# FFN block: output tiles gated and added in separate steps over four z tiles, vector-engine order rearranged, and the end of the last chunk shortened with per-tile signals

A Trainium2 kernel in raw Bass, reviewed for correctness before it was run.

## The reference

~~~python
import numpy as np
import jax
import jax.numpy as jnp
def _softmax(x, axis=-1):
    return jax.nn.softmax(x, axis=axis)
def _gelu(x):
    return jax.nn.gelu(x, approximate=True)
def _silu(x):
    return jax.nn.silu(x)
def _sigmoid(x):
    return jax.nn.sigmoid(x)
def _layernorm(x, axis=-1, eps=1e-05):
    m = jnp.mean(x, axis=axis, keepdims=True)
    v = jnp.var(x, axis=axis, keepdims=True)
    return (x - m) / jnp.sqrt(v + eps)
def _scatter_add(tgt, idx, src, axis=0):
    return tgt.at[idx].add(src)
def _segment_sum(src, seg, n):
    return jax.ops.segment_sum(src, seg, n)
kernel_name = 'mk_adaln_d1_jaxref_r4_8400cc'
def setup_inputs(seed: int=0):
    np.random.seed(seed)
    _w = jnp.asarray
    def _L0_attn_setup():
        import jax, jax.numpy as jnp
        import numpy as np
        H = 16
        D = 128
        M = 16
        ROPE = 64
        THETA = 10000.0
        WIN = 128
        CAP = 50.0
        G = 4
        HID = 512
        QC = 128
        INTER = 512
        def rope_cache(t):
            inv = 1.0 / THETA ** (jnp.arange(0, ROPE, 2, dtype=jnp.float32) / ROPE)
            ang = jnp.arange(t, dtype=jnp.float32)[:, None] * inv[None, :]
            return (jnp.cos(ang), jnp.sin(ang))
        def apply_partial_rope(x, cos, sin):
            x1 = x[..., :ROPE // 2]
            x2 = x[..., ROPE // 2:ROPE]
            rest = x[..., ROPE:]
            return jnp.concatenate([x1 * cos - x2 * sin, x1 * sin + x2 * cos, rest], axis=-1)
        def rmsnorm(x, w, eps=1e-06):
            return x * jax.lax.rsqrt(jnp.mean(x * x, axis=-1, keepdims=True) + eps) * w
        def attend(scores, mask, sink, v, sub):
            b, h, t, _ = scores.shape
            logits = jnp.where(mask, scores, jnp.float32(-1e+30))
            sink_col = jnp.broadcast_to(sink[None, :, None, None], (b, h, t, 1))
            probs = jax.nn.softmax(jnp.concatenate([logits, sink_col], axis=-1), axis=-1)[..., :-1]
            return jnp.einsum(sub, probs, v)
        key = jax.random.key(seed)
        ks = jax.random.split(key, 12)
        s = 0.02
        return {'h': jax.random.normal(ks[0], (2, 512, HID), dtype=jnp.float32), 'Wq_c': jax.random.normal(ks[1], (HID, QC), dtype=jnp.float32) * s, 'Wq_up': jax.random.normal(ks[2], (QC, H * D), dtype=jnp.float32) * s, 'Wk': jax.random.normal(ks[3], (HID, D), dtype=jnp.float32) * s, 'Wv': jax.random.normal(ks[4], (HID, D), dtype=jnp.float32) * s, 'W_comp': jax.random.normal(ks[5], (M * HID, D), dtype=jnp.float32) * s, 'q_norm_w': jnp.ones((D,), dtype=jnp.float32), 'k_norm_w': jnp.ones((D,), dtype=jnp.float32), 'sink': jnp.zeros((H,), dtype=jnp.float32), 'Wg': jax.random.normal(ks[6], (G, H // G * D, INTER), dtype=jnp.float32) * s, 'Wo': jax.random.normal(ks[7], (G * INTER, HID), dtype=jnp.float32) * s}
    _L0_attn_in = _L0_attn_setup()
    def _L0_ffn_setup():
        import jax, jax.numpy as jnp
        import numpy as np
        DIM = 512
        HID = 1408
        ZERO_POINT = 128.0
        def _qlinear(x, wq, scale):
            W = (wq.astype(jnp.float32) - ZERO_POINT) * scale[:, None]
            return jnp.einsum('bsd,hd->bsh', x, W)
        key = jax.random.key(seed)
        ks = jax.random.split(key, 7)
        B, S = (4, 512)
        sg = jax.random.uniform(ks[1], (HID,)) * (0.02 / np.sqrt(DIM)) + 0.0001
        su = jax.random.uniform(ks[3], (HID,)) * (0.02 / np.sqrt(DIM)) + 0.0001
        sd = jax.random.uniform(ks[5], (DIM,)) * (0.02 / np.sqrt(HID)) + 0.0001
        return {'x': jax.random.normal(ks[0], (B, S, DIM), dtype=jnp.float32), 'wq_gate': jax.random.randint(ks[2], (HID, DIM), 0, 64, dtype=jnp.int32), 's_gate': sg, 'wq_up': jax.random.randint(ks[4], (HID, DIM), 0, 64, dtype=jnp.int32), 's_up': su, 'wq_down': jax.random.randint(ks[6], (DIM, HID), 0, 64, dtype=jnp.int32), 's_down': sd}
    _L0_ffn_in = _L0_ffn_setup()
    _L0_c = _w((lambda *s: np.random.randn(*s).astype(np.float32) * 0.05)(2, 512))
    _L0_wmod = _w((lambda *s: np.random.randn(*s).astype(np.float32) * 0.05)(512, 6 * 512) * 512 ** (-0.5))
    _d = {'L0_attn_h': _L0_attn_in['h'], 'L0_attn_Wq_c': _L0_attn_in['Wq_c'], 'L0_attn_Wq_up': _L0_attn_in['Wq_up'], 'L0_attn_Wk': _L0_attn_in['Wk'], 'L0_attn_Wv': _L0_attn_in['Wv'], 'L0_attn_W_comp': _L0_attn_in['W_comp'], 'L0_attn_q_norm_w': _L0_attn_in['q_norm_w'], 'L0_attn_k_norm_w': _L0_attn_in['k_norm_w'], 'L0_attn_sink': _L0_attn_in['sink'], 'L0_attn_Wg': _L0_attn_in['Wg'], 'L0_attn_Wo': _L0_attn_in['Wo'], 'L0_ffn_wq_gate': _L0_ffn_in['wq_gate'], 'L0_ffn_s_gate': _L0_ffn_in['s_gate'], 'L0_ffn_wq_up': _L0_ffn_in['wq_up'], 'L0_ffn_s_up': _L0_ffn_in['s_up'], 'L0_ffn_wq_down': _L0_ffn_in['wq_down'], 'L0_ffn_s_down': _L0_ffn_in['s_down'], 'L0_c': _L0_c, 'L0_wmod': _L0_wmod}
    _x0 = _d['L0_attn_h']
    _d['L0_attn_h'] = jax.random.normal(jax.random.fold_in(jax.random.key(seed), 1), (2, 1024, 512), dtype=_x0.dtype)
    del _x0
    return _d
def reference(L0_attn_h, L0_attn_Wq_c, L0_attn_Wq_up, L0_attn_Wk, L0_attn_Wv, L0_attn_W_comp, L0_attn_q_norm_w, L0_attn_k_norm_w, L0_attn_sink, L0_attn_Wg, L0_attn_Wo, L0_ffn_wq_gate, L0_ffn_s_gate, L0_ffn_wq_up, L0_ffn_s_up, L0_ffn_wq_down, L0_ffn_s_down, L0_c, L0_wmod):
    def _L0_attn_ref(h, Wq_c, Wq_up, Wk, Wv, W_comp, q_norm_w, k_norm_w, sink, Wg, Wo):
        import jax, jax.numpy as jnp
        import numpy as np
        H = 16
        D = 128
        M = 16
        ROPE = 64
        THETA = 10000.0
        WIN = 128
        CAP = 50.0
        G = 4
        HID = 512
        QC = 128
        INTER = 512
        def rope_cache(t):
            inv = 1.0 / THETA ** (jnp.arange(0, ROPE, 2, dtype=jnp.float32) / ROPE)
            ang = jnp.arange(t, dtype=jnp.float32)[:, None] * inv[None, :]
            return (jnp.cos(ang), jnp.sin(ang))
        def apply_partial_rope(x, cos, sin):
            x1 = x[..., :ROPE // 2]
            x2 = x[..., ROPE // 2:ROPE]
            rest = x[..., ROPE:]
            return jnp.concatenate([x1 * cos - x2 * sin, x1 * sin + x2 * cos, rest], axis=-1)
        def rmsnorm(x, w, eps=1e-06):
            return x * jax.lax.rsqrt(jnp.mean(x * x, axis=-1, keepdims=True) + eps) * w
        def attend(scores, mask, sink, v, sub):
            b, h, t, _ = scores.shape
            logits = jnp.where(mask, scores, jnp.float32(-1e+30))
            sink_col = jnp.broadcast_to(sink[None, :, None, None], (b, h, t, 1))
            probs = jax.nn.softmax(jnp.concatenate([logits, sink_col], axis=-1), axis=-1)[..., :-1]
            return jnp.einsum(sub, probs, v)
        b, t, _ = h.shape
        cos, sin = rope_cache(t)
        q = (h @ Wq_c @ Wq_up).reshape(b, t, H, D).transpose(0, 2, 1, 3)
        q = rmsnorm(apply_partial_rope(q, cos, sin), q_norm_w)
        k_sw = rmsnorm(apply_partial_rope(h @ Wk, cos, sin), k_norm_w)
        v_sw = h @ Wv
        nb = t // M
        ck = rmsnorm(h.reshape(b, nb, M * HID) @ W_comp, k_norm_w)
        scale = 1.0 / jnp.sqrt(jnp.float32(D))
        pos = jnp.arange(t)
        blk_end = jnp.arange(nb) * M + (M - 1)
        valid = blk_end[None, :] < pos[:, None]
        c_scores = jnp.einsum('bhtd,bnd->bhtn', q, ck) * scale
        c_out = attend(c_scores, valid[None, None], sink, ck, 'bhtn,bnd->bhtd')
        sw_scores = jnp.einsum('bhtd,bsd->bhts', q, k_sw) * scale
        sw_scores = CAP * jnp.tanh(sw_scores / CAP)
        sw_mask = (pos[None, :] <= pos[:, None]) & (pos[:, None] - pos[None, :] < WIN)
        sw_out = attend(sw_scores, sw_mask[None, None], sink, v_sw, 'bhts,bsd->bhtd')
        ao = (c_out + sw_out).transpose(0, 2, 1, 3).reshape(b, t, G, H // G * D)
        inter = jnp.einsum('btgf,gfi->btgi', ao, Wg)
        return inter.reshape(b, t, G * INTER) @ Wo
    def _L0_ffn_ref(x, wq_gate, s_gate, wq_up, s_up, wq_down, s_down):
        import jax, jax.numpy as jnp
        import numpy as np
        DIM = 512
        HID = 1408
        ZERO_POINT = 128.0
        def _qlinear(x, wq, scale):
            W = (wq.astype(jnp.float32) - ZERO_POINT) * scale[:, None]
            return jnp.einsum('bsd,hd->bsh', x, W)
        gate = _qlinear(x, wq_gate, s_gate)
        gate = jax.nn.silu(gate)
        up = _qlinear(x, wq_up, s_up)
        return _qlinear(gate * up, wq_down, s_down)
    x = L0_attn_h
    mod = (_silu(L0_c) @ L0_wmod).reshape(L0_c.shape[0], 6, 1, -1)
    sa, ca, ga, sb, cb, gb = (mod[:, 0], mod[:, 1], mod[:, 2], mod[:, 3], mod[:, 4], mod[:, 5])
    ga = (2 * (ga >= 0) - 1) * jnp.maximum(jnp.abs(ga), 0.25)
    gb = (2 * (gb >= 0) - 1) * jnp.maximum(jnp.abs(gb), 0.25)
    h = _layernorm(x, axis=-1) * (1 + ca) + sa
    x = x + ga * _L0_attn_ref(h, L0_attn_Wq_c, L0_attn_Wq_up, L0_attn_Wk, L0_attn_Wv, L0_attn_W_comp, L0_attn_q_norm_w, L0_attn_k_norm_w, L0_attn_sink, L0_attn_Wg, L0_attn_Wo)
    h = _layernorm(x, axis=-1) * (1 + cb) + sb
    x = x + gb * _L0_ffn_ref(h, L0_ffn_wq_gate, L0_ffn_s_gate, L0_ffn_wq_up, L0_ffn_s_up, L0_ffn_wq_down, L0_ffn_s_down)
    return x
_drawn_inputs = setup_inputs
def setup_inputs(seed=0):
    import zlib
    import numpy as np
    out = dict(_drawn_inputs(seed))
    spreads = {'L0_attn_q_norm_w': (1.0, 0.6), 'L0_attn_k_norm_w': (1.0, 0.6), 'L0_attn_sink': (0.0, 2.0)}
    factors = {'L0_attn_Wk': 8.0,
     'L0_attn_Wv': 7.146,
     'L0_ffn_s_gate': 8.0,
     'L0_ffn_s_up': 8.0,
     'L0_ffn_s_down': 8.0}
    for name, (base, spread) in spreads.items():
        noise = np.random.default_rng([zlib.crc32(name.encode()), seed]).standard_normal(out[name].shape)
        drawn = base * np.exp(spread * noise) if base else spread * noise
        out[name] = jnp.asarray(drawn.astype(out[name].dtype))
    for name, factor in factors.items():
        out[name] = (out[name] * factor).astype(out[name].dtype)
    return out
~~~

## The kernel before

This version passed the check below.

Parts that the change does not touch are left out, as marked.

~~~python
from contextlib import ExitStack
import concourse.bass as bass
from concourse import mybir
F32 = mybir.dt.float32
F32R = mybir.dt.float32r
U32 = mybir.dt.uint32
I32 = mybir.dt.int32
ALU = mybir.AluOpType
ACT = mybir.ActivationFunctionType
AX = mybir.AxisListType
P = 128
BATCH, SEQ, C = 2, 1024, 512
KC = C // P
TILES = BATCH * SEQ // P
TPB = SEQ // P
CHUNK = 4
CHUNKS = TILES // CHUNK
W = CHUNK * P
H, D, M = 16, 128, 16
HALF = 32
NB = SEQ // M
HG = 4
GPT = H // HG
GROUPS = TILES * GPT
UNROLL = 2 * GPT
CAP = 50.0
SCALE = float(D) ** -0.5
INTER = 512
HID = 1408
HB = HID // P
EARLY = 5
ZERO_POINT = 128.0
WB = 3 * C
PIECES = 8
PIECE = HB * WB // PIECES
CUTS = 6
EXACT_SQUARES = 4096.0 ** 2
LN_EPS, RMS_EPS = 1e-5, 1e-6
SINK_LIMIT = 88.0
K_LOW, K_UP, K_INSIDE, K_CMASK = 0, P, 2 * P, 3 * P
K_PERSIST = K_CMASK + TPB * NB
K_ROPE = K_PERSIST
K_IDENT = K_ROPE + TPB * P
K_ALL = K_IDENT + P
# ... lines 45 to 49 left out
def build_program(nc, x_in, W_qkv, Wq_up, W_comp, q_w, k_w, sink, W_go,
                  wq_blocks, s_blocks, s_down, cond, wmod, table, out):
    with ExitStack() as whole:
        def sb(scope, name, shape, dt=F32):
            return scope.enter_context(nc.sbuf_tensor(name, shape, dt))
        banks = whole.enter_context(nc.psum_tensor("banks", [P, 8, 512], F32))
        bank = [banks[:, i] for i in range(8)]
        x_mid = nc.dram_tensor("x_mid", [TILES * P, C], F32, kind="Internal").ap()
        dram = lambda name, shape: nc.dram_tensor(name, shape, F32, kind="Internal").ap()
# ... lines 59 to 69 left out
        words_out = whole.enter_context(nc.semaphore("words_out"))
# ... lines 71 to 73 left out
        xs_in = [whole.enter_context(nc.semaphore(f"xs_in{slot}")) for slot in range(2)]
# ... lines 75 to 80 left out
        for name in ("stat", "var", "rs", "z_done", "tr_mm"):
            norm[name] = whole.enter_context(nc.semaphore("g_" + name))
# ... lines 83 to 103 left out
def semaphores(nc, scope, prefix=""):
# ... lines 105 to 109 left out
    def sem(name):
        made.append(nc.alloc_semaphore(prefix + name))
        return made[-1]
    return sem
RING = 8
SPLITS = 4
EARLY_SPLITS = 4
STEPS = 16
KV = 2 * D
# ... lines 119 to 133 left out
def front_block(nc, scope, sb, banks, bank, own, x_tok, W_qkv, W_comp, W_go, Wq_up, q_w, k_w, sink, cond, wmod,
                s_down, table, kons, ident, csil, arena, q_parts, k_parts, v_parts, ck_parts, ckq_parts,
                sinkb, sink_e, fold, ga, wup, modT2, row):
    sem = semaphores(nc, scope)
    STORES = 2 * 16
    (hT, raw_qkv, wqc, wkv, hfull, ksq, kn, rope_all, ropa, ropb, q_out, k_out, v_out, v32, v_less, zeros, comp_raw,
# ... lines 140 to 146 left out
    TWO = 2 * KC * C
# ... lines 148 to 180 left out
    def _(sp):
        def load_x(c):
# ... lines 183 to 185 left out
            for t in range(CHUNK):
                sp.dma_start(xs[:, slot, t], token_rows(x_tok, c * CHUNK + t)).then_inc((x_even, x_odd)[slot], 16)
        def load_comp(m):
            if m >= RING + EARLY_SPLITS:
# ... lines 190 to 234 left out
    def _(act):
# ... lines 236 to 256 left out
        def channels(c, b):
            act.wait_ge(hT_mm, c + 1)
            for k in range(KC):
                if c:
                    act.wait_ge(h_lo, KC * (c - 1) + k + 1)
                for out in (hT[:, 0, k, c * CHUNK:(c + 1) * CHUNK].rearrange("p t n -> p (t n)"), hfull[:, k]):
                    act.activation(out, bank[k][:], ACT.Identity, scale=modT[:, KC + k, b:b + 1],
                                   bias=modT[:, k, b:b + 1]).then_inc(h_hi, 1)
        def query_key_value(c, b):
            act.wait_ge(qc_mm, c + 1)
# ... lines 267 to 278 left out
        def store_query_value(c):
            tiles = slice(c * CHUNK, (c + 1) * CHUNK)
            act.wait_ge(q_lo, c + 1)
            act.dma_start(q_parts[tiles].rearrange("t p a n -> p t a n"), q_out[:].bitcast(F32)).then_inc(stored, 16)
            act.wait_ge(v_dlo, c + 1)
            act.wait_ge(v_lo, c + 1)
# ... lines 285 to 371 left out
    def _(dve):
# ... lines 373 to 375 left out
        def normal(c):
# ... lines 377 to 380 left out
            for t in range(CHUNK):
                dve.bn_stats(stats[:, t], xs[:, slot, t]).then_inc(stats_done, 1)
            for t in range(CHUNK):
                dve.wait_ge(stats_done, CHUNK * c + t + 1)
# ... lines 385 to 387 left out
            for t in range(CHUNK):
                dve.tensor_scalar(xs[:, slot, t], xs[:, slot, t], meanvar[:, t, 0:1], rstd[:, t, 0:1],
                                  ALU.subtract, ALU.mult).then_inc(z_done, 1)
        def channels_low(c):
            for k in range(KC):
                dve.wait_ge(h_hi, 2 * (KC * c + k) + 2)
                at = hT[:, :, k, c * CHUNK:(c + 1) * CHUNK].rearrange("p a t n -> p a (t n)")
                dve.tensor_tensor(at[:, 1], hfull[:, k], at[:, 0].bitcast(F32), ALU.subtract).then_inc(h_lo, 1)
        def query_key_value(c, b):
            dve.wait_ge(q_hi, c + 1)
            dve.tensor_tensor(q_out[:, :, 1], bank[4][:].rearrange("p (t n) -> p t n", t=CHUNK),
                              q_out[:, :, 0].bitcast(F32), ALU.subtract).then_inc(q_lo, 1)
            dve.wait_ge(k_sq, c + 1)
            if c:
                dve.wait_ge(k_rs, 2 * c)
            dve.tensor_reduce(kss[:], ksq[:], AX.X, ALU.add).then_inc(k_sum, 1)
            dve.wait_ge(v_hi, c + 1)
            dve.tensor_tensor(v_out[:, :, 0, 1], v32[:, c * CHUNK + b:(c + 1) * CHUNK + b],
                              v_out[:, :, 0, 0].bitcast(F32), ALU.subtract).then_inc(v_lo, 1)
            dve.wait_ge(k_rs, 2 * (c + 1))
            if c >= 2:
# ... lines 409 to 412 left out
            dve.tensor_tensor(v_out[:, :, 1, 1], v_less[:], v_out[:, :, 1, 0].bitcast(F32),
                              ALU.subtract).then_inc(v_dlo, 1)
        def key(c):
            dve.wait_ge(k_hi, c + 1)
            dve.scalar_tensor_tensor(k_out[:, :, 1], bank[7][:].rearrange("p (t n) -> p t n", t=CHUNK), kqw[:, 0:1],
                                     k_out[:, :, 0].bitcast(F32), ALU.mult, ALU.subtract).then_inc(k_lo, 1)
        dve.wait_ge(zeroed, 3)
        normal(0)
# ... lines 421 to 423 left out
        dve.wait_ge(w_split, 2)
        dve.tensor_tensor(wqc[:, 1], raw_qc, wqc[:, 0].bitcast(F32), ALU.subtract).then_inc(w_split, 1)
        dve.tensor_tensor(wkv[:, 1], raw_kv, wkv[:, 0].bitcast(F32), ALU.subtract).then_inc(w_split, 1)
        dve.wait_ge(small_in, 16 * 4)
        dve.tensor_tensor(kqw[:], kw_col[:], qw_col[:], ALU.mult).then_inc(kqw_done, 1)
# ... lines 429 to 438 left out
        def comp(m):
            dve.wait_ge(comp_hi, m - EARLY_SPLITS + 1)
            dve.tensor_tensor(comp_w[:, m % SPLITS, 1], comp_raw[:, m % RING], comp_w[:, m % SPLITS, 0].bitcast(F32),
                              ALU.subtract).then_inc(comp_lo, 1)
        def go_low(n):
            dve.wait_ge(go_hi, n + 1)
            dve.tensor_tensor(go[:, n % 4, 1], go_raw[:, n % 4], go[:, n % 4, 0].bitcast(F32), ALU.subtract).then_inc(go_lo, 1)
        def fold_low(g):
            for f in range(HG):
                dve.wait_ge(f_hi, HG * g + f + 1)
                dve.tensor_tensor(fold[:, g * HG + f, 1], bank[fold_bank(g) + f][:], fold[:, g * HG + f, 0].bitcast(F32),
                                  ALU.subtract).then_inc(f_lo, 1)
        for m in range(EARLY_SPLITS, M):
            comp(m)
# ... lines 453 to 456 left out
        dve.wait_ge(ck_act, 1)
        dve.tensor_tensor(ck_raw[:], ck_raw[:], bank[0][:, P:2 * P], ALU.add).then_inc(ck_sum, 1)
        dve.wait_ge(ck_pool, 2)
        dve.tensor_scalar(ck_nd[:], bank[1][:, 0:P], cs1[:, 1:2], None, ALU.mult).then_inc(ck_dve, 1)
# ... lines 461 to 463 left out
        dve.scalar_tensor_tensor(ckq[:, :, 1], bank[2][:, 0:P].rearrange("p (b n) -> p b n", b=BATCH), qw_col[:, 0:1],
                                 ckq[:, :, 0].bitcast(F32), ALU.mult, ALU.subtract).then_inc(ckq_lo, 1)
        dve.wait_ge(ck_act, 5)
        dve.tensor_tensor(ck_pad[:, :, 1], bank[3][:, 0:BATCH * P].rearrange("p (b n) -> p b n", b=BATCH),
                          ck_pad[:, :, 0].bitcast(F32), ALU.subtract).then_inc(ck_dve, 1)
        for n in range(4, STEPS):
            go_low(n)
            if n == 4:
                dve.wait_ge(up_hi, 1)
                dve.tensor_tensor(wup[:, 1], raw_up[:], wup[:, 0].bitcast(F32), ALU.subtract).then_inc(up_lo, 1)
            if n % 4 == 0:
                fold_low(n // 4 - 1)
# ... lines 476 to 486 left out
    def _(pool):
        pool.wait_ge(zeroed, 3)
        def inverse_deviation(c):
            pool.wait_ge(var_done, CHUNK * (c + 1))
            if c:
                pool.wait_ge(z_done, CHUNK * c)
            pool.tensor_scalar(rstd[:, :, 0], meanvar[:, :, 1], 1.0, LN_EPS, ALU.mult, ALU.add).then_inc(rstd_done, 1)
            pool.wait_ge(rstd_done, 2 * c + 1)
            pool.tensor_tensor(rstd[:, :, 0], rstd[:, :, 0], minus_half[:], ALU.pow).then_inc(rstd_done, 1)
        def key_value(c, b):
# ... lines 497 to 499 left out
            pool.tensor_tensor(v_less[:], v32[:, c * CHUNK + b + 1:(c + 1) * CHUNK + b + 1],
                               v32[:, c * CHUNK + b:(c + 1) * CHUNK + b], ALU.subtract).then_inc(v_diff, 1)
            pool.wait_ge(k_sum, c + 1)
            if c:
                pool.wait_ge(k_scaled, c)
            pool.tensor_scalar(kr[:], kss[:], 1.0 / D, RMS_EPS, ALU.mult, ALU.add).then_inc(k_rs, 1)
            pool.wait_ge(k_rs, 2 * c + 1)
            pool.tensor_tensor(kr[:], kr[:], minus_half[:], ALU.pow).then_inc(k_rs, 1)
# ... lines 508 to 515 left out
            pool.wait_ge(k_rope1, 3 * c + 3)
            pool.tensor_tensor(x[:, :, 0:2 * HALF], ropa[:], ropb[:], ALU.add).then_inc(k_rope, 1)
        def comp(m):
            pool.wait_ge(comp_in[m], 16)
            pool.tensor_copy(comp_w[:, m, 0], comp_raw[:, m]).then_inc(comp_pool, 1)
            pool.wait_ge(comp_pool, m + 1)
            pool.tensor_tensor(comp_w[:, m, 1], comp_raw[:, m], comp_w[:, m, 0].bitcast(F32), ALU.subtract).then_inc(comp_early, 1)
        inverse_deviation(0)
        for i in range(CHUNKS + 1):
# ... lines 525 to 532 left out
        pool.wait_ge(ck_act, 2)
        pool.tensor_scalar(cs1[:, 1:2], cs1[:, 0:1], 1.0 / D, RMS_EPS, ALU.mult, ALU.add).then_inc(ck_pool, 1)
        pool.wait_ge(ck_pool, 1)
        pool.tensor_tensor(cs1[:, 1:2], cs1[:, 1:2], minus_half[:, 0:1], ALU.pow).then_inc(ck_pool, 1)
    @block.tensor
    def _(pe):
        def transpose(c):
            pe.wait_ge(z_done, CHUNK * (c + 1))
            if c:
                pe.wait_ge(h_hi, 2 * KC * c)
            for k in range(KC):
                for t in range(CHUNK):
                    last = pe.transpose(bank[k][:, t * P:(t + 1) * P], xs[:, c % 2, t, k * P:(k + 1) * P], ident)
            last.then_inc(hT_mm, 1)
        def query_key_value(c):
# ... lines 548 to 551 left out
            for k in range(KC):
                pe.wait_ge(h_lo, KC * c + k + 1)
                for n, (a, b) in enumerate(((0, 0), (0, 1), (1, 0))):
                    last = pe.matmul(bank[4][:], wqc[:, a, k],
# ... lines 556 to 594 left out
        PER = P // M
# ... lines 596 to 670 left out
def gate_steps(dve, bank, sign, mag, gate, step):
    for b in range(BATCH):
        dve.tensor_scalar(sign, bank[b][:], 0.0, 2.0, ALU.is_ge, ALU.mult).then_inc(step, 1)
        dve.tensor_scalar(mag, bank[b][:], -1.0, None, ALU.mult).then_inc(step, 1)
        dve.wait_ge(step, 5 * b + 2)
        dve.tensor_scalar(sign, sign, -1.0, None, ALU.add).then_inc(step, 1)
        dve.scalar_tensor_tensor(mag, bank[b][:], 0.25, mag, ALU.max, ALU.max).then_inc(step, 1)
        dve.wait_ge(step, 5 * b + 4)
        dve.tensor_tensor(gate[:, b], sign, mag, ALU.mult).then_inc(step, 1)
        dve.wait_ge(step, 5 * b + 5)
def attend_block(nc, scope, sb, banks, bank, x_tok, x_mid, q_parts, k_parts, v_parts, ck_parts, ckq_parts, table, kons, ident,
                 low, wup, fold, sinkb, sink_e, ga, wq_blocks, wq_words, words_out, s_blocks, sg, arena, inexact,
                 xs_ffn, xs_in, norm):
    sem = semaphores(nc, scope)
    WG = HG * P
    KEYS = 2 * P + NB
# ... lines 687 to 702 left out
    MASKED, WHOLE = 0, 1
# ... lines 704 to 726 left out
    Q, T, O, Y = bank[0:4]
    S = banks[:, 4:8]
    S_PREV, S_NOW, S_COMP = S[:, :, 0:P], S[:, :, P:2 * P], S[:, :, 2 * P:KEYS]
    BODIES = GROUPS // UNROLL
    FIRST_OF_BATCH = (0, BODIES // BATCH)
    EVERY = tuple(range(BODIES))
    PER = NB // TPB
    DEPTH = 6
    HALF_HEADS = HG // 2
    LENGTH = float(D) ** 0.5
    class At:
# ... lines 738 to 750 left out
        def tiles(self, back=0):
            return self.tile() + (1 - back)
# ... lines 753 to 777 left out
    def _(pe):
# ... lines 779 to 850 left out
        def project_first(g):
            wait(pe, "ao_lo", g.n())
            if g.j == 0:
                wait(pe, "y_st", g.tile())
# ... lines 855 to 929 left out
    def _(dve):
        def out_low(g):
            wait(dve, "ao_hi", g.n())
            dve.tensor_tensor(aoT[:, g.slot, 1], O[:], aoT[:, g.slot, 0].bitcast(F32), ALU.subtract).then_inc(s["ao_lo"], 1)
        def compressed_logits(g):
            wait(dve, "sc_mm", g.n())
            wait(dve, "c_sub", g.n(4))
            at = K_CMASK + (g.tile() % TPB) * NB
            mask = kons[:, at:at + g.blocks].unsqueeze(1).broadcast_to([P, HG, g.blocks])
            dve.scalar_tensor_tensor(logits[:, g.j, :, 0:g.blocks], S_COMP[:, :, 0:g.blocks], LENGTH * SCALE, mask,
                                     ALU.mult, ALU.add).then_inc(s["c_log"], 1)
        def merge(g):
            up = kons[:, K_UP:K_UP + P].bitcast(U32).unsqueeze(1).broadcast_to([P, HG, P])
# ... lines 943 to 947 left out
        def probs_low(g):
            wait(dve, "p_hi", g.n())
            dve.tensor_tensor(pp[:, g.slot, WHOLE, 1], T[:], pp[:, g.slot, WHOLE, 0].bitcast(F32), ALU.subtract
                              ).then_inc(s["p_lo"], 1)
        def compressed_low(g):
            wait(dve, "cT_hi", g.n())
            for half in range(2):
                rows, across = slice(half * NB, (half + 1) * NB), slice((1 - half) * NB, (2 - half) * NB)
                last = dve.tensor_tensor(pcS[across, g.slot, :, half], T[rows, 0:2 * P].rearrange("p (a n) -> p a n", n=P),
                                         pcS[rows, g.slot, :, half].bitcast(F32), ALU.subtract)
            last.then_inc(s["cT_lo"], 1)
        def masked_low(g):
# ... lines 960 to 963 left out
        def query_low(g):
            wait(dve, "qT_hi", g.n())
            dve.tensor_tensor(qT[:, g.slot, 1], T[:], qT[:, g.slot, 0].bitcast(F32), ALU.subtract).then_inc(s["qT_lo"], 1)
        def scale_query(g):
            wait(dve, "q_rs", g.n())
# ... lines 969 to 971 left out
        def compressed_sum(g):
            wait(dve, "c_exp", g.n())
            dve.tensor_reduce(csm[:, g.slot], cs[:, g.slot], AX.X, ALU.add).then_inc(s["c_sum"], 1)
            wait(dve, "c_sum", g.n())
            wait(dve, "c_nrm", g.n(2))
            dve.reciprocal(crs[:, g.slot], csm[:, g.slot]).then_inc(s["c_rec"], 1)
        def window_sum(g):
            wait(dve, "exped", g.n())
            if g.starts_batch:
                inside = kons[:, K_INSIDE:K_INSIDE + P].unsqueeze(1).broadcast_to([P, HG, P])
                dve.tensor_tensor(prob[:, g.j, :, 0:P], prob[:, g.j, :, 0:P], inside, ALU.mult).then_inc(s["w_masked"], 1)
                wait(dve, "w_masked", g.c + 1 + GPT * FIRST_OF_BATCH.index(g.m))
            dve.tensor_reduce(ws[:, g.slot], prob[:, g.j], AX.X, ALU.add).then_inc(s["w_sum"], 1)
            wait(dve, "w_sum", g.n())
            wait(dve, "p_nrm", g.n(2))
            wait(dve, "p_nrm3", g.n(2))
            dve.reciprocal(wr[:, g.slot], ws[:, g.slot]).then_inc(s["w_rec"], 1)
        def tile_out(g):
            if g.j == GPT - 1:
                wait(dve, "wp_mm", g.n())
                wait(dve, "x_done", g.tile())
                dve.tensor_tensor(y_t[:], Y[:], ga[:, bass.ds(g.tile() // TPB, 1), :].rearrange("p b c -> p (b c)"),
# ... lines 994 to 1009 left out
        def first_normal():
            dve.wait_ge(norm["rs"], 2)
            for t in range(CHUNK):
                dve.tensor_scalar(norm["z"][:, t], xs_ffn[:, 0, t], norm["meanvar"][:, t, 0:1], norm["rstd"][:, t:t + 1],
                                  ALU.subtract, ALU.mult).then_inc(norm["z_done"], 1)
        steps(dve, (4, out_low), (5, tile_out), (3, probs_low), (2, compressed_logits), (2, merge), (3, masked_low),
              (3, compressed_low), (2, compressed_max), (2, window_sum), (0, scale_query), (1, query_low), (2, compressed_sum),
# ... lines 1017 to 1021 left out
        wait(dve, "flagged", 2)
        dve.tensor_scalar(flag[:, 1:2], flag[:, 0:1], -1.0, 1.0, ALU.mult, ALU.add).then_inc(s["flagged"], 1)
        wait(dve, "flag_mm", 1)
        dve.tensor_copy(inexact[:], Q[:, 0:1])
    @block.gpsimd
    def _(pool):
# ... lines 1028 to 1032 left out
        def square_sum(g):
            wait(pool, "q_sq", g.n())
            wait(pool, "q_sc", g.n(2))
            pool.tensor_tensor(rq[:, g.slot], ss[:, g.slot], epsilon[:], ALU.add).then_inc(s["q_ms"], 1)
        def rsqrt(g):
            wait(pool, "q_ms", g.n())
            pool.tensor_tensor(rq[:, g.slot], rq[:, g.slot], exponent[:], ALU.pow).then_inc(s["q_rs"], 1)
        def compressed_less_max(g):
# ... lines 1041 to 1043 left out
            pool.tensor_tensor(cs[:, g.slot], logits[:, g.j], cmx[:, g.slot].unsqueeze(2).broadcast_to([P, HG, NB + 1]),
                               ALU.subtract).then_inc(s["c_sub"], 1)
        def rotate(g):
            wait(pool, "q_sc", g.n())
# ... lines 1048 to 1056 left out
            wait(pool, "q_r1", g.n(per=3))
            pool.tensor_tensor(x[:, :, 0:2 * HALF], x[:, :, 0:2 * HALF], ropb[:], ALU.add).then_inc(s["q_rope"], 1)
        def compressed_over_sum(g):
            wait(pool, "c_rec", g.n())
# ... lines 1061 to 1069 left out
        def add_tile(g):
            if g.j == GPT - 1:
                slot = g.tile_slot
                wait(pool, "y_st", g.tiles())
                wait(pool, f"x_in{slot}", g.loaded())
                pool.tensor_tensor(x_t[:, slot], x_t[:, slot], y_t[:], ALU.add).then_inc(s["x_done"], 1)
        wait(pool, "consts", 7)
        def first_deviation():
            pool.wait_ge(norm["var"], CHUNK)
            pool.tensor_scalar(norm["rstd"][:], norm["meanvar"][:, :, 1], 1.0, LN_EPS, ALU.mult, ALU.add).then_inc(norm["rs"], 1)
            pool.wait_ge(norm["rs"], 1)
            pool.tensor_tensor(norm["rstd"][:], norm["rstd"][:], norm["minus_half"][:], ALU.pow).then_inc(norm["rs"], 1)
# ... lines 1082 to 1084 left out
    def _(sp):
# ... lines 1086 to 1111 left out
            sp.dma_start(x_t[:, slot], token_rows(x_tok, t)).then_inc(s[f"x_in{slot}"], 16)
        for t in range(4):
            if t == 3:
                store(0, 0, 0)
                load_x(2, 0)
            load(t, t % 2)
            if t < 2:
                load_x(t, t)
            if t == 1:
                sp.dma_start(sg[:], s_blocks).then_inc(s["small_in"], 16)
        with sp.Fori(2, TILES // 2) as n:
            for slot in range(2):
                t = 2 * n + slot
                store(2 * n + (slot - 3), 1 - slot, n + (slot - 3) // 2)
                load_x(2 * n + (slot - 1), 1 - slot)
                load(t, slot)
        load_ffn_chunk(sp, x_mid, xs_ffn, xs_in, 0)
        for t in range(TILES - 3, TILES):
            store(t, t % 2, t // 2)
            if t == TILES - 3:
                load_x(TILES - 1, (TILES - 1) % 2)
        sp.wait_ge(s["w_squared"], PIECES * CUTS)
        load_ffn_chunk(sp, x_mid, xs_ffn, xs_in, 1)
        sp.wait_ge(s["small_in"], 16)
def load_ffn_chunk(sp, x_mid, xs, x_in, c):
    sp.dma_start(xs[:, c % 2], x_mid[c * W:(c + 1) * W, :].rearrange("(t p) c -> p t c", p=P)).then_inc(x_in[c % 2], 16)
def ffn_block(nc, scope, sb, bank, x_mid, out_tok, ident, arena, xs, x_in, wq_words, words_out, sg, row, modT, inexact,
              norm):
    sem = semaphores(nc, scope, "g_")
    w_hi = sb(scope, "w_hi", [P, HB, WB], F32R)
    w_lo = sb(scope, "w_lo", [P, HB, WB], F32R)
    parts = (w_hi, w_lo)
    XS = 2 * CHUNK * C
    gu = arena[:, XS:XS + 2 * W].rearrange("p (s w) -> p s w", s=2)
    z, stats, meanvar, rstd, minus_half = (norm[n] for n in ("z", "stats", "meanvar", "rstd", "minus_half"))
    stat, var, rs, z_done, tr_mm = (norm[n] for n in ("stat", "var", "rs", "z_done", "tr_mm"))
    scaled = z[:, 0]
    hfull = sb(scope, "hfull2", [P, W])
    hT = sb(scope, "hT2", [P, 2, 2, KC, W], F32R)
    gus = sb(scope, "gus", [P, 2, 2, W], F32R)
    x_out = [sem("x_out0"), sem("x_out1")]
    hi_done, lo_done = sem("hi_done"), sem("lo_done")
    w_in = [sem(f"w_in{h}") for h in range(HB)]
    h_hi, h_lo, gu_mm, silued, gued, gu_hi, gu_lo, dn_mm, y1, y2, y_pool = map(sem, (
        "h_hi h_lo gu_mm silued gued gu_hi gu_lo dn_mm y1 y2 y_pool".split()))
    POOL_TILES = 2
    block = scope.enter_context(nc.Block())
    Y, GU = bank[0:4], bank[4:8]
    AHEAD = HB - KC
    LAST = (CHUNKS - 1) % 2
    def channel_bank(c, k):
        return GU[k] if c == 0 else GU[2 * ((HB * (c - 1) + AHEAD + k) % 2)]
    @block.sync
    def _(sp):
        sp.wait_ge(words_out, 16 * PIECES)
        for h in range(HB):
            sp.dma_start(w_lo[:, h].bitcast(F32), wq_words[:, h * WB:(h + 1) * WB]).then_inc(w_in[h], 16)
        for c in range(2, CHUNKS):
            slot = c % 2
            sp.wait_ge(y2, CHUNK * (c - 1))
            sp.dma_start(out_tok[(c - 2) * W:(c - 1) * W, :].rearrange("(t p) c -> p t c", p=P), xs[:, slot]
                         ).then_inc(x_out[slot], 16)
            sp.wait_ge(x_out[slot], 16 * (c // 2))
            load_ffn_chunk(sp, x_mid, xs, x_in, c)
        for c in range(CHUNKS - 2, CHUNKS):
            for t in range(CHUNK):
                if c == CHUNKS - 1 and t < POOL_TILES:
                    sp.wait_ge(y_pool, t + 1)
                elif c == CHUNKS - 1:
                    sp.wait_ge(y2, CHUNK * c + t - POOL_TILES + 1)
                else:
                    sp.wait_ge(y2, CHUNK * c + t + 1)
                sp.dma_start(out_tok[(c * CHUNK + t) * P:(c * CHUNK + t + 1) * P, :], xs[:, c % 2, t]
                             ).then_inc(x_out[c % 2], 16)
        for slot in range(2):
            sp.wait_ge(x_out[slot], 16 * (CHUNKS // 2 - 1 + CHUNK))
    @block.tensor
    def _(pe):
        def weights(h, passes):
            pe.wait_ge(hi_done, h + 1)
            if len(passes) == 3:
                pe.wait_ge(lo_done, h + 1)
        def down(c, h, passes):
            pe.wait_ge(gu_lo, HB * c + h + 1)
            if c == 0:
                weights(h, passes)
            for t in range(CHUNK):
                if h == 0 and c:
                    pe.wait_ge(y1, CHUNK * (c - 1) + t + 1)
                for n, (w, x) in enumerate(passes):
                    last = pe.matmul(Y[t][:], gus[:, (HB * c + h) % 2, x, t * P:(t + 1) * P],
                                     parts[w][:, h, 2 * C:3 * C],
                                     start=(h == 0 and n == 0), stop=(h == HB - 1 and n == len(passes) - 1))
            last.then_inc(dn_mm, 1)
        def transpose(c, k):
            pe.wait_ge(z_done, CHUNK * (c + 1))
            for t in range(CHUNK):
                last = pe.transpose(channel_bank(c, k)[:, t * P:(t + 1) * P], z[:, t, k * P:(k + 1) * P], ident)
            last.then_inc(tr_mm, 1)
        def chunks(passes):
            for c in range(CHUNKS):
                for h in range(HB):
                    n = HB * c + h
                    if n >= 2:
                        pe.wait_ge(gued, n - 1)
                    ahead = h >= AHEAD and c + 1 < CHUNKS
                    if ahead:
                        transpose(c + 1, h - AHEAD)
                    if n == 0:
                        pe.wait_ge(h_hi, 2 * 2)
                    if c == 0:
                        weights(h, passes)
                    for w in (1, 0):
                        if w == 0 and ahead:
                            pe.wait_ge(h_hi, 2 * (KC * (c + 1) + h - AHEAD) + 2)
                        for k in range(KC):
                            if h == 0 and w == 1:
                                pe.wait_ge(h_lo, KC * c + k + 1)
                            for q, (a, x) in enumerate(passes):
                                cols = slice(w * C + k * P, w * C + (k + 1) * P)
                                last = pe.matmul(GU[2 * (n % 2) + w][:], parts[a][:, h, cols], hT[:, c % 2, x, k],
                                                 start=(k == 0 and q == 0), stop=(k == KC - 1 and q == len(passes) - 1))
                    last.then_inc(gu_mm, 1)
                    if n:
                        down((n - 1) // HB, (n - 1) % HB, passes)
            down(CHUNKS - 1, HB - 1, passes)
        low_parts = pe.value_load(inexact[0:1, 0:1], min_val=0, max_val=P)
        with pe.If(low_parts == 0):
            chunks(((0, 0), (0, 1)))
        with pe.If(low_parts > 0):
            chunks(((0, 0), (0, 1), (1, 0)))
    @block.scalar
    def _(act):
        def channels(c, k):
            n, b = KC * c + k, c // (CHUNKS // BATCH)
            act.wait_ge(tr_mm, n + 1)
            if c >= 2:
                act.wait_ge(gu_mm, HB * (c - 1))
            if n:
                act.wait_ge(h_lo, n)
            act.activation(hT[:, c % 2, 0, k], channel_bank(c, k)[:], ACT.Identity, scale=modT[:, KC + k, b:b + 1],
                           bias=modT[:, k, b:b + 1]).then_inc(h_hi, 1)
            act.activation(hfull[:], channel_bank(c, k)[:], ACT.Identity, scale=modT[:, KC + k, b:b + 1],
                           bias=modT[:, k, b:b + 1]).then_inc(h_hi, 1)
        for k in range(KC):
            channels(0, k)
        for c in range(CHUNKS):
            for h in range(HB):
                n = HB * c + h
                if h >= AHEAD and c + 1 < CHUNKS:
                    channels(c + 1, h - AHEAD)
                act.wait_ge(gu_mm, n + 1)
                if n >= 2:
                    act.wait_ge(gu_lo, n - 1)
                act.activation(gu[:, n % 2], GU[2 * (n % 2)][:], ACT.Silu,
                               scale=sg[:, 0, h:h + 1]).then_inc(silued, 1)
                act.wait_ge(gued, n + 1)
                if n >= 2:
                    act.wait_ge(dn_mm, n - 1)
                act.activation(gus[:, n % 2, 0], gu[:, n % 2], ACT.Copy).then_inc(gu_hi, 1)
    @block.vector
    def _(dve):
        def weight_high(h):
            dve.wait_ge(w_in[h], 16)
            dve.tensor_scalar(w_hi[:, h], w_lo[:, h].bitcast(I32), -ZERO_POINT, None, ALU.add).then_inc(hi_done, 1)
        def weight_low(h):
            dve.wait_ge(hi_done, h + 1)
            dve.scalar_tensor_tensor(w_lo[:, h], w_lo[:, h].bitcast(I32), -ZERO_POINT, w_hi[:, h].bitcast(F32),
                                     ALU.add, ALU.subtract).then_inc(lo_done, 1)
        def statistics(c):
            slot = c % 2
            dve.wait_ge(x_in[slot], 16 * (c // 2 + 1))
            if c:
                dve.wait_ge(rs, 2 * c)
            for t in range(CHUNK):
                dve.bn_stats(stats[:, t], xs[:, slot, t]).then_inc(stat, 1)
            for t in range(CHUNK):
                dve.wait_ge(stat, CHUNK * c + t + 1)
                dve.bn_aggr(meanvar[:, t], stats[:, t]).then_inc(var, 1)
        def normal(c, tiles):
            dve.wait_ge(rs, 2 * (c + 1))
            if c:
                dve.wait_ge(tr_mm, KC * c)
            for t in tiles:
                dve.tensor_scalar(z[:, t], xs[:, c % 2, t], meanvar[:, t, 0:1], rstd[:, t:t + 1],
                                  ALU.subtract, ALU.mult).then_inc(z_done, 1)
        def channels_low(c, k):
            dve.wait_ge(h_hi, 2 * (KC * c + k) + 2)
            dve.tensor_tensor(hT[:, c % 2, 1, k], hfull[:], hT[:, c % 2, 0, k].bitcast(F32), ALU.subtract
                              ).then_inc(h_lo, 1)
        def tiles_out(c):
            dve.wait_ge(dn_mm, HB * (c + 1))
            if c + 1 < CHUNKS:
                dve.wait_ge(tr_mm, KC * (c + 2))
            for t in range(CHUNK):
                n = CHUNK * c + t
                if n:
                    dve.wait_ge(y2, n)
                dve.tensor_tensor(scaled, Y[t][:], row[:, c // (CHUNKS // BATCH)], ALU.mult).then_inc(y1, 1)
                dve.wait_ge(y1, n + 1)
                dve.tensor_tensor(xs[:, c % 2, t], xs[:, c % 2, t], scaled, ALU.add).then_inc(y2, 1)
        channels_low(0, 0)
        weight_high(0)
        for k in range(1, KC):
            channels_low(0, k)
        weight_high(1)
        weight_low(0)
        for c in range(CHUNKS):
            for h in range(HB):
                n = HB * c + h
                if h >= AHEAD and c + 1 < CHUNKS:
                    channels_low(c + 1, h - AHEAD)
                if c == 0 and h + 2 < HB:
                    weight_high(h + 2)
                if c == 0 and h + 1 < HB:
                    weight_low(h + 1)
                dve.wait_ge(silued, n + 1)
                dve.scalar_tensor_tensor(gu[:, n % 2], GU[2 * (n % 2) + 1][:], sg[:, 1, h:h + 1],
                                         gu[:, n % 2],
                                         ALU.mult, ALU.mult).then_inc(gued, 1)
                if h == 0 and c:
                    tiles_out(c - 1)
                if c + 1 < CHUNKS:
                    if h == 3:
                        statistics(c + 1)
                    elif h in (4, 5):
                        normal(c + 1, range(2 * h - 8, 2 * h - 6))
        dve.wait_ge(dn_mm, HB * CHUNKS)
        for t in range(CHUNK):
            dve.tensor_tensor(z[:, t], Y[t][:], row[:, BATCH - 1], ALU.mult).then_inc(y1, 1)
        for t in range(POOL_TILES, CHUNK):
            dve.wait_ge(y1, CHUNK * (CHUNKS - 1) + t + 1)
            dve.tensor_tensor(xs[:, LAST, t], xs[:, LAST, t], z[:, t], ALU.add).then_inc(y2, 1)
    @block.gpsimd
    def _(pool):
        for c in range(CHUNKS):
            for h in range(HB):
                n = HB * c + h
                if h == 3 and c + 1 < CHUNKS:
                    k = c + 1
                    pool.wait_ge(var, CHUNK * (k + 1))
                    pool.wait_ge(z_done, CHUNK * k)
                    pool.tensor_scalar(rstd[:], meanvar[:, :, 1], 1.0, LN_EPS, ALU.mult, ALU.add).then_inc(rs, 1)
                    pool.wait_ge(rs, 2 * k + 1)
                    pool.tensor_tensor(rstd[:], rstd[:], minus_half[:], ALU.pow).then_inc(rs, 1)
                pool.wait_ge(gu_hi, n + 1)
                if n >= 2:
                    pool.wait_ge(dn_mm, n - 1)
                pool.tensor_tensor(gus[:, n % 2, 1], gu[:, n % 2], gus[:, n % 2, 0].bitcast(F32),
                                   ALU.subtract).then_inc(gu_lo, 1)
        for t in range(POOL_TILES):
            pool.wait_ge(y1, CHUNK * (CHUNKS - 1) + t + 1)
            pool.tensor_tensor(xs[:, LAST, t], xs[:, LAST, t], z[:, t], ALU.add).then_inc(y_pool, 1)
def _table(np):
    t = np.zeros((P, K_ALL), np.float32)
    p = np.arange(P)
    i = (p % (P // M)) * M + p // (P // M)
    t[:, K_IDENT:K_IDENT + P] = np.eye(P)
    t[:, K_LOW:K_LOW + P] = i[:, None] <= i[None, :]
    t[:, K_UP:K_UP + P] = i[:, None] < i[None, :]
    t[:, K_INSIDE:K_INSIDE + P] = i[:, None] >= i[None, :]
    inv = np.float32(1.0) / np.float32(10000.0) ** (np.arange(0, 2 * HALF, 2, dtype=np.float32) / np.float32(2 * HALF))
    ang = np.arange(SEQ, dtype=np.float32)[:, None] * inv[None, :].astype(np.float32)
    cos, sin = np.cos(ang), np.sin(ang)
    rope = np.concatenate([cos, cos, -sin, sin], axis=1).reshape(TPB, P, P)[:, i]
    t[:, K_ROPE:K_IDENT] = rope.transpose(1, 0, 2).reshape(P, TPB * P)
    pos, end = np.arange(SEQ), np.arange(NB) * M + M - 1
    mask = np.where(end[None, :] < pos[:, None], 0.0, -1e30).reshape(TPB, P, NB)[:, i]
    t[:, K_CMASK:K_PERSIST] = mask.transpose(1, 0, 2).reshape(P, TPB * NB)
    return t
_SMALL = ["L0_attn_q_norm_w", "L0_attn_k_norm_w", "L0_attn_sink"]
_LAST = ["L0_ffn_s_down", "L0_c"]
def _layouts(np, inputs):
    def contraction_first(w):
        return w.reshape(HB, P, KC, P).transpose(3, 0, 2, 1).reshape(P, HB, C)
    gate, up = (contraction_first(inputs[n]) for n in ("L0_ffn_wq_gate", "L0_ffn_wq_up"))
    down = inputs["L0_ffn_wq_down"].reshape(C, HB, P).transpose(2, 1, 0)
    blocks = np.concatenate([gate, up, down], axis=2).reshape(P, HB * WB)
    scales = np.stack([inputs[n].reshape(HB, P).T for n in ("L0_ffn_s_gate", "L0_ffn_s_up")], axis=1)
    rows = lambda w, n: w.reshape(n, P, w.shape[-1]).transpose(1, 0, 2)
    qkv = np.concatenate([rows(inputs[n], KC) for n in ("L0_attn_Wq_c", "L0_attn_Wk", "L0_attn_Wv")], axis=2)
    comp = rows(inputs["L0_attn_W_comp"], M * KC)
# ... lines 1394 to 1401 left out
def kernel(**inputs):
# ... lines 1403 to 1413 left out
    for name, a in order:
        arrays[f"in_{name}"] = a
        args.append(nc.dram_tensor(f"in_{name}", a.shape, mybir.dt.from_np(a.dtype), kind="ExternalInput").ap())
    out = nc.dram_tensor("out", (BATCH, SEQ, C), F32, kind="ExternalOutput").ap()
# ... lines 1418 to 1421 left out
~~~

## The change

For chunks 0 to 2 the FFN epilogue used one scratch tile, so each gate multiply after the first waited for the previous add. The new version gates all four tiles into `z` at once and spreads the adds over the next two hidden blocks. The gated product now goes ahead of weight preparation on the vector engine, so the rest of the pipeline starts sooner. At the end, the down projection signals each finished tile separately, and the vector engine computes the last low part in place of the slower Pool engine.

~~~diff
--- before.py
+++ after.py
@@ -1144,17 +1144,16 @@
     XS = 2 * CHUNK * C
     gu = arena[:, XS:XS + 2 * W].rearrange("p (s w) -> p s w", s=2)
     z, stats, meanvar, rstd, minus_half = (norm[n] for n in ("z", "stats", "meanvar", "rstd", "minus_half"))
     stat, var, rs, z_done, tr_mm = (norm[n] for n in ("stat", "var", "rs", "z_done", "tr_mm"))
-    scaled = z[:, 0]
     hfull = sb(scope, "hfull2", [P, W])
     hT = sb(scope, "hT2", [P, 2, 2, KC, W], F32R)
     gus = sb(scope, "gus", [P, 2, 2, W], F32R)
     x_out = [sem("x_out0"), sem("x_out1")]
     hi_done, lo_done = sem("hi_done"), sem("lo_done")
     w_in = [sem(f"w_in{h}") for h in range(HB)]
-    h_hi, h_lo, gu_mm, silued, gued, gu_hi, gu_lo, dn_mm, y1, y2, y_pool = map(sem, (
-        "h_hi h_lo gu_mm silued gued gu_hi gu_lo dn_mm y1 y2 y_pool".split()))
+    h_hi, h_lo, gu_mm, silued, gued, gu_hi, gu_lo, dn_mm, dn_tile, y1, y2, y_pool = map(sem, (
+        "h_hi h_lo gu_mm silued gued gu_hi gu_lo dn_mm dn_tile y1 y2 y_pool".split()))
     POOL_TILES = 2
     block = scope.enter_context(nc.Block())
     Y, GU = bank[0:4], bank[4:8]
     AHEAD = HB - KC
@@ -1201,9 +1200,12 @@
                 for n, (w, x) in enumerate(passes):
                     last = pe.matmul(Y[t][:], gus[:, (HB * c + h) % 2, x, t * P:(t + 1) * P],
                                      parts[w][:, h, 2 * C:3 * C],
                                      start=(h == 0 and n == 0), stop=(h == HB - 1 and n == len(passes) - 1))
-            last.then_inc(dn_mm, 1)
+                if (c, h) == (CHUNKS - 1, HB - 1):
+                    last.then_inc(dn_tile, 1)
+            if (c, h) != (CHUNKS - 1, HB - 1):
+                last.then_inc(dn_mm, 1)
         def transpose(c, k):
             pe.wait_ge(z_done, CHUNK * (c + 1))
             for t in range(CHUNK):
                 last = pe.transpose(channel_bank(c, k)[:, t * P:(t + 1) * P], z[:, t, k * P:(k + 1) * P], ident)
@@ -1292,25 +1294,29 @@
             dve.wait_ge(rs, 2 * (c + 1))
             if c:
                 dve.wait_ge(tr_mm, KC * c)
             for t in tiles:
+                if c >= 1:
+                    dve.wait_ge(y2, CHUNK * (c - 1))
                 dve.tensor_scalar(z[:, t], xs[:, c % 2, t], meanvar[:, t, 0:1], rstd[:, t:t + 1],
                                   ALU.subtract, ALU.mult).then_inc(z_done, 1)
         def channels_low(c, k):
             dve.wait_ge(h_hi, 2 * (KC * c + k) + 2)
             dve.tensor_tensor(hT[:, c % 2, 1, k], hfull[:], hT[:, c % 2, 0, k].bitcast(F32), ALU.subtract
                               ).then_inc(h_lo, 1)
-        def tiles_out(c):
-            dve.wait_ge(dn_mm, HB * (c + 1))
-            if c + 1 < CHUNKS:
+        def gate_tiles(c):
+            last = c + 1 == CHUNKS
+            if not last:
+                dve.wait_ge(dn_mm, HB * (c + 1))
                 dve.wait_ge(tr_mm, KC * (c + 2))
             for t in range(CHUNK):
-                n = CHUNK * c + t
-                if n:
-                    dve.wait_ge(y2, n)
-                dve.tensor_tensor(scaled, Y[t][:], row[:, c // (CHUNKS // BATCH)], ALU.mult).then_inc(y1, 1)
-                dve.wait_ge(y1, n + 1)
-                dve.tensor_tensor(xs[:, c % 2, t], xs[:, c % 2, t], scaled, ALU.add).then_inc(y2, 1)
+                if last:
+                    dve.wait_ge(dn_tile, t + 1)
+                dve.tensor_tensor(z[:, t], Y[t][:], row[:, c // (CHUNKS // BATCH)], ALU.mult).then_inc(y1, 1)
+        def add_tiles(c, tiles):
+            for t in tiles:
+                dve.wait_ge(y1, CHUNK * c + t + 1)
+                dve.tensor_tensor(xs[:, c % 2, t], xs[:, c % 2, t], z[:, t], ALU.add).then_inc(y2, 1)
         channels_low(0, 0)
         weight_high(0)
         for k in range(1, KC):
             channels_low(0, k)
@@ -1320,29 +1326,31 @@
             for h in range(HB):
                 n = HB * c + h
                 if h >= AHEAD and c + 1 < CHUNKS:
                     channels_low(c + 1, h - AHEAD)
+                dve.wait_ge(silued, n + 1)
+                dve.scalar_tensor_tensor(gu[:, n % 2], GU[2 * (n % 2) + 1][:], sg[:, 1, h:h + 1],
+                                         gu[:, n % 2],
+                                         ALU.mult, ALU.mult).then_inc(gued, 1)
+                if n == HB * CHUNKS - 1:
+                    dve.wait_ge(gu_hi, n + 1)
+                    dve.tensor_tensor(gus[:, n % 2, 1], gu[:, n % 2], gus[:, n % 2, 0].bitcast(F32),
+                                      ALU.subtract).then_inc(gu_lo, 1)
                 if c == 0 and h + 2 < HB:
                     weight_high(h + 2)
                 if c == 0 and h + 1 < HB:
                     weight_low(h + 1)
-                dve.wait_ge(silued, n + 1)
-                dve.scalar_tensor_tensor(gu[:, n % 2], GU[2 * (n % 2) + 1][:], sg[:, 1, h:h + 1],
-                                         gu[:, n % 2],
-                                         ALU.mult, ALU.mult).then_inc(gued, 1)
-                if h == 0 and c:
-                    tiles_out(c - 1)
+                if c and h == 0:
+                    gate_tiles(c - 1)
+                elif c and h in (1, 2):
+                    add_tiles(c - 1, range(2 * h - 2, 2 * h))
                 if c + 1 < CHUNKS:
                     if h == 3:
                         statistics(c + 1)
                     elif h in (4, 5):
                         normal(c + 1, range(2 * h - 8, 2 * h - 6))
-        dve.wait_ge(dn_mm, HB * CHUNKS)
-        for t in range(CHUNK):
-            dve.tensor_tensor(z[:, t], Y[t][:], row[:, BATCH - 1], ALU.mult).then_inc(y1, 1)
-        for t in range(POOL_TILES, CHUNK):
-            dve.wait_ge(y1, CHUNK * (CHUNKS - 1) + t + 1)
-            dve.tensor_tensor(xs[:, LAST, t], xs[:, LAST, t], z[:, t], ALU.add).then_inc(y2, 1)
+        gate_tiles(CHUNKS - 1)
+        add_tiles(CHUNKS - 1, range(POOL_TILES, CHUNK))
     @block.gpsimd
     def _(pool):
         for c in range(CHUNKS):
             for h in range(HB):
@@ -1353,8 +1361,10 @@
                     pool.wait_ge(z_done, CHUNK * k)
                     pool.tensor_scalar(rstd[:], meanvar[:, :, 1], 1.0, LN_EPS, ALU.mult, ALU.add).then_inc(rs, 1)
                     pool.wait_ge(rs, 2 * k + 1)
                     pool.tensor_tensor(rstd[:], rstd[:], minus_half[:], ALU.pow).then_inc(rs, 1)
+                if n == HB * CHUNKS - 1:
+                    break
                 pool.wait_ge(gu_hi, n + 1)
                 if n >= 2:
                     pool.wait_ge(dn_mm, n - 1)
                 pool.tensor_tensor(gus[:, n % 2, 1], gu[:, n % 2], gus[:, n % 2, 0].bitcast(F32),
~~~

## The check

The check is the build for the chip, then a run in the instruction-level simulator with its race detector on. The run must end, and the outputs must be finite and agree with the reference within bounds. The ways it can end:

A. it passes
B. a data race: two accesses to the same memory (SBUF, PSUM or DRAM) that nothing orders, a PSUM bank conflict among them
C. a semaphore race: a wait that different increments can meet, or an increment or clear that is not ordered with a wait and can change what the wait sees
D. deadlock or hang: instructions wait on each other for ever, whether the build finds the cycle, the simulator stops, or the run times out
E. NaN or inf turns up in an output or on the way
F. wrong values: finite, but they differ from the reference by more than the check allows
G. a read of memory that was never written or still holds another tile's data, or an access out of bounds
H. the build refuses the kernel: no space, an operand or instruction that the hardware rules do not allow, or a check of the builder such as low-precision accumulation
I. the chip stops the program with an error

## The review, before the run

Constants: CHUNKS = 4, HB = 11, KC = 4, CHUNK = 4, AHEAD = 7. The last hidden block is n = 43.

**`gu_lo`, least trusted.** Pool used to make all 44 increments. It now stops at `if n == HB * CHUNKS - 1: break`, so it makes 43 (n = 0..42). The vector engine makes the remaining one at n = 43. A counting wait on two producers is only sound if the same increments meet it in every order the code allows.

- The vector subtract waits for `gu_hi` 44.
- Scalar reaches `gu_hi` 44 after `gued` 44, `act.wait_ge(gu_lo, n - 1)` = 42 and `act.wait_ge(dn_mm, n - 1)` = 42.
- `dn_mm` 42 is `down(3, 8)`, which waited only for `gu_lo` 42.
- `gu_mm` 44 is issued before `down(3, 9)`, and the tensor engine's `gued` wait there is 42.

Nothing in this chain includes Pool's 43rd increment, for n = 42. Pool needs only `gu_hi` 43 and `dn_mm` 41 to start that subtract, and it may finish at any later time.

Meanwhile `down(3, 9)` executes `pe.wait_ge(gu_lo, HB * c + h + 1)` with value 43. With 42 increments in place, Pool's increment for n = 42 or the vector engine's for n = 43 can satisfy it. In the second case the matmul reads `gus[:, 0, 1]` before Pool has written it.

In likely timing Pool wins. Its subtract should take about 1.1 µs by the Trainium skill's GPSIMD Engine Reference (about 2.6 cycles per two-input element). The other path needs a Silu, a product, a copy and a subtract in turn. That is timing, not ordering, and a race detector should reject it. The wait for 44 in `down(3, 10)` needs both producers and is sound. A separate semaphore for the last block, or a vector wait for `gu_lo` 43 before its subtract, would close the gap.

**Operands of the moved subtract.** The old reader of `gus[:, 1, 1]` is `down(3, 8)`, covered through `dn_mm` 42 and `gu_hi` 44. The product in `gu[:, 1]` is covered through `gued` 44, Scalar, then `gu_hi` 44. Safe.

**`dn_mm` / `dn_tile`.** `dn_mm` now ends at 43. Its largest waits are 42 (Scalar), 41 (Pool, at n = 42) and 33 (`gate_tiles(2)`). `dn_tile` has one producer and reaches 4. Vector reads `Y[t]` only after that tile's final matmul, while the tensor engine works in a different bank. Safe.

**`z`.**
- `gate_tiles(c)` waits for `tr_mm` `KC * (c + 2)`, so the next chunk's transposes are done.
- `normal(k)` waits for `y2` `4 * (k - 1)`, exactly the adds of chunks 0..k-2.
- The final gate follows the adds of chunk 2 through later `gued` increments, the tensor engine and `dn_tile`.
- Pool waits for `y1` 13 and 14 before reading tiles 0 and 1.

**`y1`, `y2`, stores.** `y1` reaches 16 and `y2` reaches 14. The store waits are 9..12 for chunk 2, then 13 and 14 for tiles 2 and 3, with `y_pool` 1 and 2 for tiles 0 and 1. Reload of a slot waits for `y2` 4 or 8, met at h = 2, before `statistics` at h = 3. `down(c, 0)` still waits for `y1` per tile before overwriting `Y[t]`.

**Deadlock.** Before the loop `hi_done` is 2 and `lo_done` is 1, enough for n = 0. Each iteration's `gued` then releases `weight_high(h + 2)` and `weight_low(h + 1)`. The tensor engine's n = 1 needs `lo_done` 2, given after `gued` 1, and later blocks repeat this. No cycle. The final `gu_hi` wait depends on Scalar and on what Scalar waits for (`gu_mm` 44, `gued` 44, `gu_lo` 42 and `dn_mm` 42), none of which needs the vector engine's last subtract.

**Shapes, dtypes, numerics.** The vector subtract matches Pool's operands and F32R output. The arithmetic is unchanged, and no uninitialised read appears under correct ordering.

Chances: A 12%, B 9%, C 72%, D 2%, E 1%, F 2%, G 1%, H 1%, I 0%.

Forecast: C

## The result

The version failed with a semaphore race.

~~~text
SemaphoreRace: DVE (I-13258) increments semaphore 129:g_gu_lo from 43 to 44 and is not ordered after PE (I-10801)'s wait for it >= 43, which can be met by Pool (I-13414) (incremented it to 43) and also by this update: on hardware the wait may pass after either.
~~~

## The repair

A later version passed the same check. Against the failing version:

~~~diff
--- before.py
+++ after.py
@@ -1145,20 +1145,20 @@
     gu = arena[:, XS:XS + 2 * W].rearrange("p (s w) -> p s w", s=2)
     z, stats, meanvar, rstd, minus_half = (norm[n] for n in ("z", "stats", "meanvar", "rstd", "minus_half"))
     stat, var, rs, z_done, tr_mm = (norm[n] for n in ("stat", "var", "rs", "z_done", "tr_mm"))
     hfull = sb(scope, "hfull2", [P, W])
     hT = sb(scope, "hT2", [P, 2, 2, KC, W], F32R)
     gus = sb(scope, "gus", [P, 2, 2, W], F32R)
     x_out = [sem("x_out0"), sem("x_out1")]
     hi_done, lo_done = sem("hi_done"), sem("lo_done")
     w_in = [sem(f"w_in{h}") for h in range(HB)]
-    h_hi, h_lo, gu_mm, silued, gued, gu_hi, gu_lo, dn_mm, dn_tile, y1, y2, y_pool = map(sem, (
-        "h_hi h_lo gu_mm silued gued gu_hi gu_lo dn_mm dn_tile y1 y2 y_pool".split()))
+    h_hi, h_lo, gu_mm, silued, gued, gu_hi, gu_lo, dn_mm, dn_tile, gu_last, y1, y2, y_pool = map(sem, (
+        "h_hi h_lo gu_mm silued gued gu_hi gu_lo dn_mm dn_tile gu_last y1 y2 y_pool".split()))
     POOL_TILES = 2
     block = scope.enter_context(nc.Block())
     Y, GU = bank[0:4], bank[4:8]
     AHEAD = HB - KC
     LAST = (CHUNKS - 1) % 2
     def channel_bank(c, k):
         return GU[k] if c == 0 else GU[2 * ((HB * (c - 1) + AHEAD + k) % 2)]
     @block.sync
     def _(sp):
@@ -1185,19 +1185,22 @@
         for slot in range(2):
             sp.wait_ge(x_out[slot], 16 * (CHUNKS // 2 - 1 + CHUNK))
     @block.tensor
     def _(pe):
         def weights(h, passes):
             pe.wait_ge(hi_done, h + 1)
             if len(passes) == 3:
                 pe.wait_ge(lo_done, h + 1)
         def down(c, h, passes):
-            pe.wait_ge(gu_lo, HB * c + h + 1)
+            if (c, h) == (CHUNKS - 1, HB - 1):
+                pe.wait_ge(gu_last, 1)
+            else:
+                pe.wait_ge(gu_lo, HB * c + h + 1)
             if c == 0:
                 weights(h, passes)
             for t in range(CHUNK):
                 if h == 0 and c:
                     pe.wait_ge(y1, CHUNK * (c - 1) + t + 1)
                 for n, (w, x) in enumerate(passes):
                     last = pe.matmul(Y[t][:], gus[:, (HB * c + h) % 2, x, t * P:(t + 1) * P],
                                      parts[w][:, h, 2 * C:3 * C],
                                      start=(h == 0 and n == 0), stop=(h == HB - 1 and n == len(passes) - 1))
@@ -1328,19 +1331,19 @@
                 if h >= AHEAD and c + 1 < CHUNKS:
                     channels_low(c + 1, h - AHEAD)
                 dve.wait_ge(silued, n + 1)
                 dve.scalar_tensor_tensor(gu[:, n % 2], GU[2 * (n % 2) + 1][:], sg[:, 1, h:h + 1],
                                          gu[:, n % 2],
                                          ALU.mult, ALU.mult).then_inc(gued, 1)
                 if n == HB * CHUNKS - 1:
                     dve.wait_ge(gu_hi, n + 1)
                     dve.tensor_tensor(gus[:, n % 2, 1], gu[:, n % 2], gus[:, n % 2, 0].bitcast(F32),
-                                      ALU.subtract).then_inc(gu_lo, 1)
+                                      ALU.subtract).then_inc(gu_last, 1)
                 if c == 0 and h + 2 < HB:
                     weight_high(h + 2)
                 if c == 0 and h + 1 < HB:
                     weight_low(h + 1)
                 if c and h == 0:
                     gate_tiles(c - 1)
                 elif c and h in (1, 2):
                     add_tiles(c - 1, range(2 * h - 2, 2 * h))
                 if c + 1 < CHUNKS:
~~~

## Which parts matter

Each of these was run through the same check:

- only the part of the repair at lines 1154 to 1155 (from `h_hi, h_lo, gu_mm, silued, gued, gu_hi, gu_lo, dn_mm, dn_tile, y1, y2,`) of the failing version: failed with a semaphore race, as before
- the repair without its part at lines 1194 to 1194 (from `pe.wait_ge(gu_lo, HB * c + h + 1)`) of the failing version: deadlocked ("DeadlockException: Deadlock detected! / simulate(): machine quiescent with 29 timeline(s) still parked — deadlock: /   core 0 I-10810: parked on DeviceAcquire { device: Engine { engine: PE, component: WAIT_STAGE }, role: OTHER, parts: DeviceParts { mask: 65535, mode: 0 } }")
- the repair without its part at lines 1337 to 1337 (from `ALU.subtract).then_inc(gu_lo, 1)`) of the failing version: failed with a semaphore race, as before

## Why

**The fault.** The change gave `gu_lo` two producers. Pool used to increment it for every n from 0 to 43. It now leaves its loop at `if n == HB * CHUNKS - 1:` / `break`, with HB * CHUNKS = 44, so it makes 43 increments. The vector engine makes the 44th, under `if n == HB * CHUNKS - 1:`, with a subtract that ends in `ALU.subtract).then_inc(gu_lo, 1)`.

The tensor engine still counts in one sequence: `pe.wait_ge(gu_lo, HB * c + h + 1)`. That value is 43 only for c = 3, h = 9, so the wait in the message is the one in `down(3, 9)`. It is meant to say that Pool has written `gus[:, 0, 1]` for n = 42. A count of 43 does not say who made it.

The vector engine's increment is tied to these events:

- Its subtract waits for `gu_hi` 44.
- Scalar's copy for n = 43 waited for `gued` 44, `gu_lo` 42 (an earlier wait) and `dn_mm` 42.
- `dn_mm` 42 comes from `down(3, 8)`, which needed `gu_lo` 42.
- `gu_mm` 44 is issued before `down(3, 9)`.

Nothing there follows Pool's subtract for n = 42, and nothing follows the tensor engine's wait for 43. With `gu_lo` at 42, either producer can raise it to 43.

In the simulated run Pool did so first ("incremented it to 43"), and the vector engine then went "from 43 to 44". The checker objects because the opposite order is equally allowed: "on hardware the wait may pass after either".

Earlier waits are sound. Every wait for 42 or less is passed before the vector engine can reach its increment, and the wait for 44 needs all increments from both engines.

**The repair.** A new semaphore, `gu_last`, takes the vector engine's increment. `down(3, 10)` waits on it with `pe.wait_ge(gu_last, 1)`. `gu_lo` then has one producer, Pool, and ends at 43, so the wait in `down(3, 9)` can only mean Pool's write for n = 42. This cures the fault, because each wait now names its one producer.

The runs of parts agree:

- The declaration alone fails with the same race, since nothing uses the new semaphore.
- With the vector engine still incrementing `gu_lo`, the race returns. In that variant nothing increments `gu_last` either, so the wait on it could never be met. The run stopped at the race before showing that.
- Without the tensor engine's part, the run deadlocks. In code order, Pool's break and the vector engine's `gu_last` increment are both single events at n = 43. `down(3, 10)` is the tensor engine's last call in `chunks`, and its wait still asks for `gu_lo` 44 while `gu_lo` stops at 43. The report names the engine, PE, but prints no semaphore name, so this placement rests on the counts.

The rest of the change is untouched by the repair and stands in the passing version: gating into four `z` tiles, the moved adds, the vector engine's new order and `dn_tile`.

**Not settled.** No run shows the bad order happening, nor how far the output would move if it did. A vector wait for `gu_lo` 43 before its subtract would also fix the order of the two increments (not run). Whether the checker accepts two ordered producers here is not shown.

## On a chip

Yes, it could do harm: by the code, if the vector engine's increment landed before Pool's for n = 42, the matmuls of `down(3, 9)` could read `gus[:, 0, 1]` while it still held all or part of the n = 40 low part, and nothing in the kernel would report it. The Trainium skill's architecture overview says engines run in parallel and synchronise only through semaphores, so nothing else would hold the tensor engine back. By the skill's timing figures Pool's shorter path would probably win, so any harm would probably be rare; neither its rate nor its size is shown.

## The review in hindsight

The forecast, C, was right, and the review named the semaphore, both producers and the wait value that the tool printed. The deciding step was to list what the vector engine's increment depends on and then look for Pool's last increment in that list: "Nothing in this chain includes Pool's 43rd increment, for n = 42." It then worked out that `down(3, 9)` waits for 43 and that either producer could supply it.

It also kept likely timing apart from order. It expected Pool to win, as it did in the simulated run, and did not count that as safety.

It offered two remedies, a separate semaphore and a vector wait for `gu_lo` 43. The separate semaphore now has a passing run behind it, once all its parts are in place; the other has not been run.

## What to carry to other kernels

When one step of a loop moves to another engine, check every counting semaphore that the step increments. A wait for N vouches for a write only if that write's increment is among the first N in every order the code allows; the total coming out right is not enough. For the moved increment, list what it follows, and see whether the old engine's previous increment, or the wait that expects it, is in the list. If not, give the moved step its own semaphore and change the increment and its wait together: here changing only the increment deadlocked, and leaving the increment unchanged kept the race.
